# A change to a kernel

A Trainium2 kernel in raw Bass. Each change is traced through the code before it is run; then its result is given, and at the end why.

## The inputs

From the reference program:

~~~python
kernel_name = 'mk_seq_postln_d1_jaxref_r8_59decb'
_drawn_inputs = setup_inputs
def setup_inputs(seed: int=0):
    np.random.seed(seed)
    _w = jnp.asarray
    def _L0_attn_setup():
        import jax, jax.numpy as jnp
        import numpy as np
        B, T, D = (2, 256, 512)
        H, KVH = (32, 8)
        HD = D // H
        key = jax.random.key(seed)
        ks = jax.random.split(key, 5)
        s = 0.02
        return {'x': jax.random.normal(ks[0], (B, T, D), dtype=jnp.float32), 'Wq': jax.random.normal(ks[1], (D, D), dtype=jnp.float32) * s, 'bq': jnp.zeros((D,), dtype=jnp.float32), 'Wk': jax.random.normal(ks[2], (D, KVH * HD), dtype=jnp.float32) * s, 'bk': jnp.zeros((KVH * HD,), dtype=jnp.float32), 'Wv': jax.random.normal(ks[3], (D, KVH * HD), dtype=jnp.float32) * s, 'bv': jnp.zeros((KVH * HD,), dtype=jnp.float32), 'Wo': jax.random.normal(ks[4], (D, D), dtype=jnp.float32) * s, 'bo': jnp.zeros((D,), dtype=jnp.float32)}
    _L0_attn_in = _L0_attn_setup()
    def _L0_ffn_setup():
        import jax, jax.numpy as jnp
        import numpy as np
        HIDDEN = 512
        INTER = 1376
        def _ternary_quantize(w):
            scale = jnp.mean(jnp.abs(w))
            return jnp.clip(jnp.round(w / scale), -1.0, 1.0) * scale
        key = jax.random.key(seed)
        kx, kg, ku, kd = jax.random.split(key, 4)
        x = jax.random.normal(kx, (2, 256, HIDDEN), dtype=jnp.float32)
        w_gate = _ternary_quantize(jax.random.normal(kg, (INTER, HIDDEN), dtype=jnp.float32) * 0.02)
        w_up = _ternary_quantize(jax.random.normal(ku, (INTER, HIDDEN), dtype=jnp.float32) * 0.02)
        w_down = _ternary_quantize(jax.random.normal(kd, (HIDDEN, INTER), dtype=jnp.float32) * 0.02)
        return {'x': x, 'w_gate': w_gate, 'w_up': w_up, 'w_down': w_down}
    _L0_ffn_in = _L0_ffn_setup()
    _d = {'L0_attn_x': _L0_attn_in['x'], 'L0_attn_Wq': _L0_attn_in['Wq'], 'L0_attn_bq': _L0_attn_in['bq'], 'L0_attn_Wk': _L0_attn_in['Wk'], 'L0_attn_bk': _L0_attn_in['bk'], 'L0_attn_Wv': _L0_attn_in['Wv'], 'L0_attn_bv': _L0_attn_in['bv'], 'L0_attn_Wo': _L0_attn_in['Wo'], 'L0_attn_bo': _L0_attn_in['bo'], 'L0_ffn_w_gate': _L0_ffn_in['w_gate'], 'L0_ffn_w_up': _L0_ffn_in['w_up'], 'L0_ffn_w_down': _L0_ffn_in['w_down']}
    _x0 = _d['L0_attn_x']
    _d['L0_attn_x'] = jax.random.normal(jax.random.fold_in(jax.random.key(seed), 1), (4, 256, 512), dtype=_x0.dtype)
    del _x0
    return _d
def setup_inputs(seed=0):
    import zlib
    import numpy as np
    out = dict(_drawn_inputs(seed))
    spreads = {'L0_attn_bq': (0.0, 0.8),
     'L0_attn_bk': (0.0, 0.8),
     'L0_attn_bv': (0.0, 0.1),
     'L0_attn_bo': (0.0, 0.1)}
    factors = {'L0_attn_Wq': 8.0, 'L0_attn_Wk': 8.0}
    for name, (base, spread) in spreads.items():
        noise = np.random.default_rng([zlib.crc32(name.encode()), seed]).standard_normal(out[name].shape)
        drawn = base * np.exp(spread * noise) if base else spread * noise
        out[name] = jnp.asarray(drawn.astype(out[name].dtype))
    for name, factor in factors.items():
        out[name] = (out[name] * factor).astype(out[name].dtype)
    return out
~~~

## The kernel

This version passes the check below. Parts that the changes do not touch are left out, as marked.

~~~python
from contextlib import ExitStack
import concourse.bass as bass
from concourse import mybir
ALU = mybir.AluOpType
ACT = mybir.ActivationFunctionType
AX = mybir.AxisListType
F32 = mybir.dt.float32
F32R = mybir.dt.float32r
BF16 = mybir.dt.bfloat16
I16 = mybir.dt.int16
I32 = mybir.dt.int32
P = 128
WARM_UP = 12
BANK = 512
LN_EPS = 1e-5
MASKED = -1e30
ROUND_TO_INT = 1.5 * 2.0 ** 23
TRUNC_OFFSET = 0.5 - 2.0 ** -13
ABS_12_BITS = 0x7FFFF000
def layer(nc, xT, x_tok, w_qkv, b_qkv, w_o, b_o, w_gate_up, w_down, out):
    D, N = xT.shape
    T = 256
    HD = 16
    H = D // HD
    KV = (w_qkv.shape[1] - D) // 2 // HD
    REP = H // KV
    NB = N // T
    TT = N // P
    C = D // P
    I_TILES = w_down.shape[0]
    HALF = N // 2
    TTH = TT // 2
    STEPS = NB * KV
    UNIT = 4
    UH = UNIT * REP
    KVD = KV * HD
    QKV = D + 2 * KVD
    W4 = 4 * HD
    EXTRA = 3 * HD
    LAG2, LAGV, LAGT = 6, 7, 8
    SCALE = float(HD) ** -0.5
    assert REP == 4 and C == 4 and T == 2 * P and QKV == 768
    ctx = ExitStack()
    with ctx:
        def keep(name, shape, dt):
            return ctx.enter_context(nc.sbuf_tensor(name, shape, dt))
        def sem(name):
            return ctx.enter_context(nc.semaphore(name))
        bank = [ctx.enter_context(nc.psum_tensor(f"bank{i}", [P, BANK], F32)) for i in range(8)]
        identity = keep("identity", [P, P], F32)
        identity_bf = keep("identity_bf", [P, P], BF16)
        later_keys = keep("later_keys", [P, REP, P], BF16)
        early_queries = keep("early_queries", [P, REP, P], BF16)
        bo_rows = keep("bo_rows", [P, D], F32)
        stats = keep("stats", [P, 2, 6], F32)
        mean_var = keep("mean_var", [P, TT, 2], F32)
        std = keep("std", [P, TT], F32)
        rstd = keep("rstd", [P, TT], F32)
        shift = keep("shift", [P, TT], F32)
        eps_col = keep("eps_col", [P, 1], F32)
        zeros = keep("zeros", [P, BANK], BF16)
        def in_turn(stack):
            return lambda name, shape, dt: stack.enter_context(nc.sbuf_tensor(name, shape, dt))
        with ExitStack() as first:
            sb = in_turn(first)
            o_tok = sb("o_tok", [P, TT, D], F32)
            with ExitStack() as attention:
                sb = in_turn(attention)
                wh = sb("wqkv_hi", [P, C, QKV], F32R)
                wl = sb("wqkv_lo", [P, C, QKV], F32R)
                xh = sb("xT_hi", [P, C, HALF], F32R)
                xl = sb("xT_lo", [P, C, HALF], F32R)
                qkv_rows = sb("qkv_rows", [P, 2, QKV], F32)
                q_stack = sb("q_stack", [P, 2, H, W4], F32)
                k_stack = sb("k_stack", [P, 2, KV, W4], F32)
                bqkv_rows = sb("bqkv_rows", [P, QKV], F32)
                QT = sb("QT", [P, H // 2, HALF], F32R)
                KT = sb("KT", [P, 2, KV, HALF], F32R)
                v_ones = sb("v_ones", [P, TT, KV, 2 * HD], F32)
                probs = sb("probs", [P, 2, 3, REP, P], F32)
                neg_max = sb("neg_max", [P, 2, 2, UH], F32)
                max_rows = sb("max_rows", [UH, 2, 2, T], F32R)
                o_cols = sb("o_cols", [P, 2, T], F32)
                inv_sum = sb("inv_sum", [P, 2, REP], F32)
                w_raw = sb("wqkv_raw", [P, C, QKV], F32)
                x_raw = sb("xT_raw", [P, C, HALF], F32)
            with ExitStack() as projection:
                sb = in_turn(projection)
                wo_raw = sb("wo_raw", [P, C, D], F32)
                woh = sb("wo_hi", [P, C, D], F32R)
                wol = sb("wo_lo", [P, C, D], F32R)
        with ExitStack() as ffn:
            sb = in_turn(ffn)
            wdh = sb("w_down_hi", [P, I_TILES, D], F32R)
            wdl = sb("w_down_lo", [P, I_TILES, D], F32R)
            x1 = sb("x1", [P, TT, D], F32)
            oh = sb("oT_hi", [P, 2, C, P], F32R)
            ol = sb("oT_lo", [P, 2, C, P], F32R)
            gu_raw = sb("gate_up_raw", [P, 2, 2, C, P], F32)
            wd_raw = sb("w_down_raw", [P, 2, D], F32)
            y = sb("y", [P, 2, D], F32)
            x1h = sb("x1T_hi", [P, C, N], F32R)
            x1l = sb("x1T_lo", [P, C, N], F32R)
            inter_q = sb("inter_q", [P, I_TILES, N], F32R)
            silu_g = sb("silu_g", [P, 2, BANK], F32)
            val = sb("val", [P, 2, BANK], F32)
            mag = sb("mag", [P, 2, BANK], F32)
            floor_mag = sb("floor_mag", [P, 2, BANK], I16)
            sign = sb("sign", [P, 2, BANK], BF16)
            q_int = sb("q_int", [P, 2, BANK], BF16)
            guh = sb("gate_up_hi", [P, 2, 2, C, P], F32R)
            gul = sb("gate_up_lo", [P, 2, 2, C, P], F32R)
        w_in = [sem(f"w_in{c}") for c in range(C)]
        x_in = [sem(f"x_in{c}") for c in range(C)]
        x_batch1_in, x2_in = sem("x_batch1_in"), sem("x2_in")
        bias_in, max_in, wo_in, x1_in = sem("bias_in"), sem("max_in"), sem("wo_in"), sem("x1_in")
        raw_in = [sem("raw_in0"), sem("raw_in1")]
        stored = [sem("stored0"), sem("stored1")]
        consts, zeroed, zeros_set = sem("consts"), sem("zeroed"), sem("zeros_set")
        w_hi, w_lo, x_hi, x_lo, x2_lo = sem("w_hi"), sem("w_lo"), sem("x_hi"), sem("x_lo"), sem("x2_lo")
        q_done, kv_done = sem("q_done"), sem("kv_done")
        q_biased, kv_biased = sem("q_biased"), sem("kv_biased")
        q_hi, k_hi, q_lo, k_lo, v_in = sem("q_hi"), sem("k_hi"), sem("q_lo"), sem("k_lo"), sem("v_in")
        stack_t = sem("stack_t")
        t_act, t_dve = sem("t_act"), sem("t_dve")
        s0_done, s1_done, max0, max1 = sem("s0_done"), sem("s1_done"), sem("max0"), sem("max1")
        max_t, max_hi, max_lo = sem("max_t"), sem("max_hi"), sem("max_lo")
        st_done, exp_done, pv_done = sem("st_done"), sem("exp_done"), sem("pv_done")
        o_out, o_t, sum_inv, o_norm = sem("o_out"), sem("o_t"), sem("sum_inv"), sem("o_norm")
        wo_hi, wo_lo, x_bo = sem("wo_is_hi"), sem("wo_is_lo"), sem("x_bo")
        ot_done, ot_hi, ot_lo, wo_done = sem("ot_done"), sem("ot_hi"), sem("ot_lo"), sem("wo_done")
        y_done, var_done, std_done, x1_done = sem("y_done"), sem("var_done"), sem("std_done"), sem("x1_done")
        x1_t, x1_hi, x1_lo = sem("x1_t"), sem("x1_hi"), sem("x1_lo")
        gu_hi, gu_lo, wd_hi, wd_lo = sem("gu_hi"), sem("gu_lo"), sem("wd_hi"), sem("wd_lo")
        gate_done, up_done, silu_done, val_done = sem("gate_done"), sem("up_done"), sem("silu_done"), sem("val_done")
        sign_done, inter_done = sem("sign_done"), sem("inter_done")
        down_done, dmag_done, dsign_done = sem("down_done"), sem("dmag_done"), sem("dsign_done")
        var2_done, std2_done, out_done = sem("var2_done"), sem("std2_done"), sem("out_done")
        shift_done, last_out_done = sem("shift_done"), sem("last_out_done")
        dve_step = sem("dve_step")
        TR = H // 2 // 4 + 1
        def copied_by(tt):
            if tt in (2, 3):
                return (0, 1, 2, 3, TR - 1), (TR - 1,)
            return ((1, 3, TR - 1), (0, 2, TR - 1)) if tt >= TTH else ((0, 2, TR - 1), (1, 3, TR - 1))
        def copies(engine, tt, j=TR - 1):
            return sum(len(copied_by(t)[engine]) for t in range(tt)) + copied_by(tt)[engine].index(j) + 1
        qkv_behind = {3: 4, 4: 5}
        stacks_behind = {0: 2, 2: 3}
        for b in range(2, NB):
            for k in range(2):
                if b > 2:
                    qkv_behind[KV * b - 7 + k] = 2 * b + k
                stacks_behind[KV * b - 3 + k] = 2 * b + k
        assert LAG2 <= KV - 2
        GU_AT = range(STEPS - 2, STEPS)
        WO_AT = range(STEPS - 2 - C, STEPS - 2)
        project_behind = {STEPS + 1 + k: k for k in range(TT - 2)}
        def at(s):
            return s // KV, s % KV, s // KV % (NB // 2)
        def qkv_banks(tt):
            return {1: (3, 4), 2: (5, 6), 3: (3, 4), 4: (3, 4), 5: (5, 6)}.get(tt, (0, 1))
        def ring(tt):
            return (5, 6, 7) if tt in (1, 2, 3) else (1, 2, 0)
        def ot_bank(tt):
            return 7 if tt == TT - 1 else 0
        def down_part(n):
            if n < TT - 1:
                return n, 0, slice(0, D), bank[4 + n % 4][:, :]
            half = n - (TT - 1)
            return TT - 1, half, slice(half * D // 2, (half + 1) * D // 2), bank[(7, 3)[half]][:, 0:D // 2]
        PAIRED = (I_TILES - 1) // 2
        def out_of_bank(copy, tt, j, done, half):
            tok = slice(tt % TTH * P, tt % TTH * P + P)
            src = bank[ring(tt)[j % 3]][:, :].rearrange("p (k q) -> p k q", k=4)
            if j < TR - 1:
                copy(QT[:, 4 * j:4 * j + 4, tok], src).then_inc(done, 1)
            else:
                keys = slice(W4 * half, W4 * half + W4)
                copy(KT[0:W4, 0, half:KV:2, tok], src[keys])
                copy(KT[W4:P, 1, half:KV:2, tok], src[keys]).then_inc(done, 1)
        block = ctx.enter_context(nc.Block())
        @block.sync
        def _(sp):
            for c in range(C):
                sp.dma_start(w_raw[:, c, :], w_qkv[c * P:(c + 1) * P, :]).then_inc(w_in[c], 16)
                sp.dma_start(x_raw[:, c, 0:T], xT[c * P:(c + 1) * P, 0:T]).then_inc(x_in[c], 16)
            sp.dma_start(x_raw[:, :, T:HALF], xT[:, T:HALF].rearrange("(c p) n -> p c n", p=P)).then_inc(x_batch1_in, 16)
            sp.dma_start(bqkv_rows[:, :], b_qkv.partition_broadcast(P)).then_inc(bias_in, 16)
            sp.dma_start(bo_rows[:, :], b_o.partition_broadcast(P)).then_inc(bias_in, 16)
            sp.wait_ge(x_lo, C + 1)
            sp.wait_ge(x_hi, C + 1)
            sp.dma_start(x_raw[:, :, :], xT[:, HALF:N].rearrange("(c p) n -> p c n", p=P)).then_inc(x2_in, 16)
            def maxima(u):
                b, g0 = u * UNIT // KV, u * UNIT % KV
                cols = slice(b % 2 * T, b % 2 * T + T)
                sp.wait_ge(max_lo, u + 1)
                sp.wait_ge(max_hi, u + 1)
                for j in range(2):
                    for r in range(2):
                        row = W4 * j + EXTRA + r
                        sp.dma_start(QT[row:row + 1, 2 * g0:2 * g0 + UH // 2, cols].bitcast(F32),
                                     max_rows[j:UH:2, u % 2, r, :].bitcast(F32)).then_inc(max_in, 16)
            for u in range(STEPS // UNIT - 2):
                maxima(u)
            sp.wait_ge(stack_t, TR * TT)
            def weights(t, slot):
                sp.dma_start(gu_raw[:, slot], w_gate_up[t]).then_inc(raw_in[slot], 16)
                sp.dma_start(wd_raw[:, slot], w_down[t]).then_inc(raw_in[slot], 16)
            weights(0, 0)
            weights(1, 1)
            for u in range(STEPS // UNIT - 2, STEPS // UNIT):
                maxima(u)
            with sp.Fori(1, PAIRED) as i:
                for k in range(2):
                    for split in (gu_hi, gu_lo, wd_hi, wd_lo):
                        sp.wait_ge(split, 2 * i + (k - 1))
                    weights(2 * i + k, k)
            for split in (gu_hi, gu_lo, wd_hi, wd_lo):
                sp.wait_ge(split, I_TILES - 2)
            weights(I_TILES - 1, 0)
            for tt in range(TT):
                if tt < TT - 1:
                    sp.wait_ge(out_done, tt + 1)
                else:
                    sp.wait_ge(last_out_done, 1)
                sp.dma_start(out[tt * P:(tt + 1) * P, :], y[:, tt % 2, :]).then_inc(stored[tt % 2], 16)
            for k in range(2):
                sp.wait_ge(stored[k], 16 * TT // 2)
        @block.gpsimd
        def _(pool):
            nc.gpsimd.memset(zeros[:, :], 0.0).then_inc(zeros_set, 1)
            nc.gpsimd.memset(identity[:, :], 0.0).then_inc(zeroed, 1)
            nc.gpsimd.memset(identity_bf[:, :], 0.0).then_inc(zeroed, 1)
            nc.gpsimd.memset(later_keys[:, :, :], 0.0).then_inc(zeroed, 1)
            nc.gpsimd.memset(early_queries[:, :, :], 0.0).then_inc(zeroed, 1)
            pool.wait_ge(zeroed, 4)
            for m in (identity, identity_bf):
                nc.gpsimd.affine_select(out=m[:, :], in_=m[:, :], compare_op=ALU.not_equal, fill=1.0, base=0,
                                        pattern=[[-1, P]], channel_multiplier=1).then_inc(consts, 1)
            for m, sign_of_key in ((later_keys, -1), (early_queries, 1)):
                nc.gpsimd.affine_select(out=m[:, :, :], in_=m[:, :, :], compare_op=ALU.is_ge, fill=MASKED, base=0,
                                        pattern=[[0, REP], [sign_of_key, P]],
                                        channel_multiplier=-sign_of_key).then_inc(consts, 1)
            nc.gpsimd.memset(q_stack[:, :, :, EXTRA:W4], 0.0).then_inc(consts, 1)
            nc.gpsimd.memset(k_stack[:, :, :, EXTRA:EXTRA + 2], 1.0).then_inc(consts, 1)
            nc.gpsimd.memset(k_stack[:, :, :, EXTRA + 2:W4], 0.0).then_inc(consts, 1)
            nc.gpsimd.memset(eps_col[:, :], LN_EPS).then_inc(consts, 1)
            nc.gpsimd.memset(v_ones[:, :, :, HD:2 * HD], 1.0).then_inc(consts, 1)
            pool.wait_ge(consts, 9)
            nc.gpsimd.memset(KT[W4:P, 0, :, :].bitcast(F32), 0.0).then_inc(consts, 1)
            pool.wait_ge(consts, 10)
            nc.gpsimd.memset(KT[0:W4, 1, :, :].bitcast(F32), 0.0).then_inc(consts, 1)
            pool.wait_ge(consts, 11)
            def stack_lo(tt):
                par = tt % 2
                pool.wait_ge(q_hi, tt + 1)
                q = qkv_rows[:, par, 0:D].rearrange("p (h d) -> p h d", d=HD)
                nc.gpsimd.tensor_tensor(q_stack[:, par, :, 2 * HD:EXTRA].bitcast(F32R), q,
                                        q_stack[:, par, :, 0:HD], ALU.subtract).then_inc(q_lo, 1)
                pool.wait_ge(k_hi, tt + 1)
                k = qkv_rows[:, par, D:D + KVD].rearrange("p (h d) -> p h d", d=HD)
                nc.gpsimd.tensor_tensor(k_stack[:, par, :, HD:2 * HD].bitcast(F32R), k,
                                        k_stack[:, par, :, 0:HD], ALU.subtract).then_inc(k_lo, 1)
            for tt in range(TT):
                stack_lo(tt)
                if tt == TTH - 1:
                    for c in range(C):
                        pool.wait_ge(x_hi, C + 1 + c + 1)
                        nc.gpsimd.tensor_tensor(xl[:, c, :], x_raw[:, c, :], xh[:, c, :].bitcast(F32),
                                                ALU.subtract).then_inc(x2_lo, 1)
            for c in range(C):
                pool.wait_ge(wo_hi, c + 1)
                nc.gpsimd.tensor_tensor(wol[:, c, :], wo_raw[:, c, :], woh[:, c, :].bitcast(F32),
                                        ALU.subtract).then_inc(wo_lo, 1)
            pool.wait_ge(x1_in, 16)
            pool.wait_ge(bias_in, 32)
            for tt in range(TT):
                nc.gpsimd.tensor_tensor(x1[:, tt, :], x1[:, tt, :], bo_rows[:, :], ALU.add).then_inc(x_bo, 1)
            def gate_up_lo(t, slot):
                pool.wait_ge(gu_hi, t + 1)
                nc.gpsimd.tensor_tensor(gul[:, slot], gu_raw[:, slot], guh[:, slot].bitcast(F32),
                                        ALU.subtract).then_inc(gu_lo, 1)
            def down_lo(t, slot):
                pool.wait_ge(wd_hi, t + 1)
                nc.gpsimd.tensor_tensor(wdl[:, t, :], wd_raw[:, slot, :], wdh[:, t, :].bitcast(F32),
                                        ALU.subtract).then_inc(wd_lo, 1)
            for split_lo in (gate_up_lo, down_lo):
                for t in range(2):
                    split_lo(t, t)
            with pool.Fori(1, PAIRED) as i:
                for k in range(2):
                    gate_up_lo(2 * i + k, k)
                    down_lo(2 * i + k, k)
            gate_up_lo(I_TILES - 1, 0)
            down_lo(I_TILES - 1, 0)
        @block.tensor
        def _(pe):
            def mm(out, lhsT, rhs, start, stop, shared=False):
                return nc.tensor.matmul(out, lhsT, rhs, start=start, stop=stop, skip_group_check=shared)
            def wait_copied(tt, j=TR - 1):
                if j in copied_by(tt)[0]:
                    pe.wait_ge(t_act, copies(0, tt, j))
                if j in copied_by(tt)[1]:
                    pe.wait_ge(t_dve, copies(1, tt, j))
            def qkv(*tiles):
                parts = ((slice(0, D), q_done), (slice(D, QKV), kv_done))
                for c in range(C):
                    if 0 in tiles:
                        pe.wait_ge(w_hi, c + 1)
                        pe.wait_ge(w_lo, c + 1)
                        pe.wait_ge(x_hi, c + 1)
                        pe.wait_ge(x_lo, c + 1)
                    if 2 in tiles and c == 0:
                        pe.wait_ge(x_hi, C + 1)
                        pe.wait_ge(x_lo, C + 1)
                    if TTH in tiles:
                        pe.wait_ge(x_hi, C + 1 + c + 1)
                        pe.wait_ge(x2_lo, c + 1)
                    for tt in tiles:
                        tok = slice(tt % TTH * P, tt % TTH * P + P)
                        for part, (cols, done) in enumerate(parts):
                            o = bank[qkv_banks(tt)[part]][:, 0:cols.stop - cols.start]
                            mm(o, xh[:, c, tok], wh[:, c, cols], c == 0, False)
                            mm(o, xh[:, c, tok], wl[:, c, cols], False, False)
                            last = mm(o, xl[:, c, tok], wh[:, c, cols], False, c == C - 1)
                            if c == C - 1:
                                last.then_inc(done, 1)
            def transpose_stacks(tt):
                par = tt % 2
                for j in range(TR):
                    if j == 0:
                        pe.wait_ge(q_lo, tt + 1)
                    if j >= 3:
                        wait_copied(tt, j - 3)
                    if j == TR - 1:
                        pe.wait_ge(k_lo, tt + 1)
                    for k in range(4):
                        if j < TR - 1:
                            src = q_stack[:, par, 2 * (4 * j + k):2 * (4 * j + k) + 2, :].rearrange("p h r -> p (h r)")
                        else:
                            src = k_stack[:, par, 2 * k:2 * k + 2, :].rearrange("p h r -> p (h r)")
                        last = nc.tensor.transpose(bank[ring(tt)[j % 3]][:, k * P:(k + 1) * P], src, identity[:, :])
                    last.then_inc(stack_t, 1)
            def scores0(s):
# ... lines 346 to 348 left out
                if qkv_behind.get(s - 1, 0) >= 6:
                    pe.wait_ge(q_biased, qkv_behind[s - 1] + 1)
                if stacks_behind.get(s - 1, 0) >= TTH:
                    wait_copied(stacks_behind[s - 1], 2)
                if g == 0:
# ... lines 354 to 360 left out
            def scores1(s):
                b, g, bh = at(s)
                if qkv_behind.get(s - 1, 0) >= 6:
                    pe.wait_ge(kv_biased, qkv_behind[s - 1] + 1)
                if stacks_behind.get(s - 1, 0) >= TTH:
                    wait_copied(stacks_behind[s - 1], 3)
                    wait_copied(stacks_behind[s - 1])
# ... lines 368 to 374 left out
            def transpose_maxima(u):
                pe.wait_ge(max1, 2 * UNIT * (u + 1))
                pe.wait_ge(max0, UNIT * (u + 1))
                if o_transposed[0]:
                    pe.wait_ge(o_norm, o_transposed[0])
                elif u == 0:
                    wait_copied(TTH - 1)
                for qt in range(2):
                    last = nc.tensor.transpose(bank[7][0:UH, qt * P:(qt + 1) * P], neg_max[:, u % 2, qt, :], identity[:, :])
                last.then_inc(max_t, 1)
# ... lines 385 to 402 left out
            def pv(s):
                b, g, bh = at(s)
                pe.wait_ge(exp_done, 3 * (s + 1))
                if s:
                    pe.wait_ge(o_out, s)
                for j in range(REP):
                    mm(bank[6][32 * j:32 * j + 32, 0:T], v_ones[:, 2 * b, g, :], probs[:, s % 2, 0:3:2, j, :], True, False, True)
                for j in range(REP):
                    last = mm(bank[6][32 * j:32 * j + 32, P:T], v_ones[:, 2 * b + 1, g, :], probs[:, s % 2, 1, j, :],
                              False, True, True)
                last.then_inc(pv_done, 1)
            o_transposed, max_transposed = [0], [0]
            def transpose_o(s):
                pe.wait_ge(o_out, s + 1)
                pe.wait_ge(max_lo, max_transposed[0])
                if s:
                    pe.wait_ge(o_norm, s)
                for qt in range(2):
                    last = nc.tensor.transpose(bank[7][:, qt * P:(qt + 1) * P], o_cols[:, s % 2, qt * P:(qt + 1) * P],
                                               identity[:, :])
                last.then_inc(o_t, 1)
                o_transposed[0] = s + 1
            def transpose_ot(tt):
                if tt == TT - 1:
                    pe.wait_ge(ot_lo, tt - 1)
                elif tt:
                    pe.wait_ge(ot_lo, tt)
                else:
                    pe.wait_ge(max0, STEPS)
                    pe.wait_ge(max1, 2 * STEPS)
# ... lines 433 to 439 left out
            def project(tt):
                pe.wait_ge(ot_hi, tt + 1)
                pe.wait_ge(ot_lo, tt + 1)
                if tt >= 2:
                    pe.wait_ge(y_done, tt - 1)
                o = bank[1 + tt % 2][:, :]
                for c in range(C):
                    mm(o, oh[:, tt % 2, c, :], woh[:, c, :], c == 0, False)
                    mm(o, oh[:, tt % 2, c, :], wol[:, c, :], False, False)
                    last = mm(o, ol[:, tt % 2, c, :], woh[:, c, :], False, c == C - 1)
                last.then_inc(wo_done, 1)
            def transpose_x1(tt):
                pe.wait_ge(x1_done, tt + 1)
                if tt == 0:
                    pe.wait_ge(exp_done, 3 * STEPS)
                    pe.wait_ge(o_out, STEPS)
                if tt >= 4:
                    pe.wait_ge(x1_lo, tt - 3)
                for c in range(C):
                    last = nc.tensor.transpose(bank[3 + tt % 4][:, c * P:(c + 1) * P], x1[:, tt, c * P:(c + 1) * P],
                                               identity[:, :])
                last.then_inc(x1_t, 1)
            pe.wait_ge(zeros_set, 1)
            for _ in range(WARM_UP):
                mm(bank[7][:, :], zeros[:, 0:P], zeros[:, :], True, True)
            qkv(0, 1)
# ... lines 466 to 473 left out
            qkv(3)
            for i in range(STEPS + LAGT):
                behind = max(qkv_behind.get(i - 1, 0), stacks_behind.get(i - 1, 0)) >= TTH and i > LAG2
                if i < STEPS:
                    scores0(i)
                    if behind:
                        scores_t(i - LAG2)
                    scores1(i)
                if i and i % UNIT == 0 and i < STEPS:
                    transpose_maxima(i // UNIT - 1)
                    max_transposed[0] = i // UNIT
                if LAG2 <= i < STEPS + LAG2 and not behind:
                    scores_t(i - LAG2)
                if i == STEPS:
                    transpose_maxima(i // UNIT - 1)
                    max_transposed[0] = i // UNIT
                if LAGV <= i < STEPS + LAGV:
                    pv(i - LAGV)
                if i == STEPS:
                    transpose_ot(0)
                if i == STEPS + LAGT - 1:
                    transpose_x1(0)
                if i >= LAGT:
                    transpose_o(i - LAGT)
                if i in project_behind and project_behind[i] + 1 < TT - 2:
                    transpose_ot(project_behind[i] + 1)
                if i in qkv_behind:
# ... lines 501 to 503 left out
                    elif qkv_behind[i] == 4:
                        pe.wait_ge(kv_biased, 4)
                    else:
                        wait_copied(3)
                    qkv(qkv_behind[i])
                if i in stacks_behind:
                    tt = stacks_behind[i]
                    if tt >= TTH:
                        pe.wait_ge(max0, i + 1)
                        pe.wait_ge(max1, 2 * (i + 1))
                    else:
                        wait_copied(tt - 1)
                    transpose_stacks(tt)
# ... lines 517 to 538 left out
            def transpose_second_half():
                for tt in range(TTH, TT):
                    transpose_x1(tt)
            for k in range(4):
                if k < 2:
                    pe.wait_ge(x1_hi, TTH * (k + 1))
                    pe.wait_ge(x1_lo, TTH * (k + 1))
                if k == 0:
                    pe.wait_ge(ot_lo, TT)
# ... lines 548 to 550 left out
                if k % 2 == 0:
                    pe.wait_ge(gu_hi, k // 2 + 1)
                    pe.wait_ge(gu_lo, k // 2 + 1)
                gate_up(k, None, transpose_second_half if k == 0 else None)
            with pe.Fori(1, PAIRED) as i:
                for k in range(4):
# ... lines 557 to 567 left out
            for n in range(TT + 1):
# ... lines 569 to 572 left out
                for t in range(I_TILES):
                    if n % TTH == 0 and t >= I_TILES - 2:
                        pe.wait_ge(inter_done, min(2 * t + 1 + n // TTH, 2 * I_TILES))
                    mm(o, inter_q[:, t, tok], wdh[:, t, cols], t == 0, False)
                    last = mm(o, inter_q[:, t, tok], wdl[:, t, cols], False, t == I_TILES - 1)
                last.then_inc(down_done, 1)
        @block.scalar
        def _(act):
            def split_x(chunks, tok):
                nc.scalar.copy(xh[:, chunks, tok], x_raw[:, chunks, tok]).then_inc(x_hi, 1)
# ... lines 583 to 589 left out
            def stack_hi(tt):
                par = tt % 2
                if tt >= 2:
                    act.wait_ge(stack_t, TR * (tt - 1))
                else:
                    act.wait_ge(consts, 11)
                act.wait_ge(q_biased, tt + 1)
# ... lines 597 to 603 left out
            def copy_stacks(tt):
                for j in copied_by(tt)[0]:
                    act.wait_ge(stack_t, TR * tt + j + 1)
                    out_of_bank(nc.scalar.copy, tt, j, t_act, 0)
            def o_hi(tt):
                act.wait_ge(ot_done, tt + 1)
                if tt >= 2:
                    act.wait_ge(wo_done, tt - 1)
                nc.scalar.copy(oh[:, tt % 2].rearrange("p c q -> p (c q)"), bank[ot_bank(tt)][:, :]).then_inc(ot_hi, 1)
            def probabilities(e):
                p = probs[:, e % 2]
                for a in range(3):
# ... lines 616 to 618 left out
                    if a < 2:
                        dst = p[:, 0:3:2, a:REP:2, :].rearrange("p c h q -> p h c q")
                        src = bank[3 + a][:, :].rearrange("p (h c q) -> p h c q", h=2, c=2)
                    else:
                        dst = p[:, 1].rearrange("p (c a) q -> p a c q", a=2)
                        src = bank[5][:, :].rearrange("p (a c q) -> p a c q", a=2, c=2)
                    nc.scalar.activation(dst, src, ACT.Exp, scale=SCALE).then_inc(exp_done, 1)
            def copy_o(e):
                act.wait_ge(pv_done, e + 1)
                if e >= 2:
                    act.wait_ge(o_t, e - 1)
                nc.scalar.copy(o_cols[:, e % 2, :], bank[6][:, 0:T]).then_inc(o_out, 1)
            def split_gate_up(slot, free=None):
                if free is not None:
                    act.wait_ge(up_done, free)
                nc.scalar.copy(guh[:, slot], gu_raw[:, slot]).then_inc(gu_hi, 1)
            def deviation(first, last, var, done):
                act.wait_ge(var, last)
                nc.scalar.activation(std[:, first:last], mean_var[:, first:last, 1], ACT.Sqrt,
                                     bias=eps_col[:, 0:1]).then_inc(done, 1)
# ... lines 639 to 643 left out
            stack_hi(3)
            for i in range(STEPS + LAGT):
                if i in project_behind:
                    o_hi(project_behind[i])
                if LAG2 <= i < STEPS + LAG2:
                    probabilities(i - LAG2)
                if i == STEPS + LAGV - 1:
                    deviation(0, TTH, var_done, std_done)
                if LAGV <= i < STEPS + LAGV:
                    copy_o(i - LAGV)
                if i in qkv_behind:
                    stack_hi(qkv_behind[i])
# ... lines 656 to 660 left out
                if i == 0:
                    act.wait_ge(x2_in, 16)
                    act.wait_ge(kv_done, TTH)
                    for c in range(C):
                        split_x(c, slice(0, HALF))
# ... lines 666 to 672 left out
            def x1_high(tt):
                act.wait_ge(x1_t, tt + 1)
                nc.scalar.copy(x1h[:, :, tt * P:(tt + 1) * P],
                               bank[3 + tt % 4][:, :].rearrange("p (c q) -> p c q", c=C)).then_inc(x1_hi, 1)
            act.wait_ge(o_out, STEPS)
            for tt in range(TT - 2, TT):
                o_hi(tt)
            for tt in range(TTH):
                x1_high(tt)
            deviation(TTH, TT, var_done, std_done)
            for tt in range(TTH, TT):
                x1_high(tt)
            def split_down(t, slot):
                nc.scalar.copy(wdh[:, t, :], wd_raw[:, slot, :]).then_inc(wd_hi, 1)
            def silu_sign(k, unit):
                act.wait_ge(gate_done, unit + 1)
                if not (isinstance(unit, int) and unit < 2):
                    act.wait_ge(inter_done, unit - 1)
                nc.scalar.activation(silu_g[:, k % 2, :], bank[2 * k][:, :], ACT.Silu, scale=1.0 / 128).then_inc(silu_done, 1)
                act.wait_ge(val_done, unit + 1)
                nc.scalar.activation(sign[:, k % 2, :], val[:, k % 2, :], ACT.Sign).then_inc(sign_done, 1)
# ... lines 694 to 730 left out
        def _(dve):
            steps = [0]
            def then(ins, base=0):
                ins.then_inc(dve_step, 1)
                steps[0] += 1
                dve.wait_ge(dve_step, base + steps[0])
            def split_x(n, chunks, tok):
                dve.wait_ge(x_hi, n + 1)
                nc.vector.tensor_tensor(xl[:, chunks, tok], x_raw[:, chunks, tok], xh[:, chunks, tok].bitcast(F32),
                                        ALU.subtract).then_inc(x_lo, 1)
# ... lines 741 to 760 left out
            def copy_stacks(tt):
                if tt == 0:
                    dve.wait_ge(consts, 11)
                for j in copied_by(tt)[1]:
                    dve.wait_ge(stack_t, TR * tt + j + 1)
                    out_of_bank(nc.vector.tensor_copy, tt, j, t_dve, 1)
            def maxima0(s):
                u, v = s // UNIT % 2, s % UNIT
                if s // UNIT >= 2 and v == 0:
                    dve.wait_ge(max_t, s // UNIT - 1)
                dve.wait_ge(s0_done, s + 1)
                nc.vector.tensor_reduce(neg_max[:, u, 0, REP * v:REP * (v + 1)],
                                        bank[0][:, :].rearrange("p (h k) -> p h k", h=REP),
                                        AX.X, ALU.max, negate=True).then_inc(max0, 1)
            def maxima1(s):
                u, v = s // UNIT % 2, s % UNIT
                for a in range(2):
                    dve.wait_ge(s1_done, 2 * s + a + 1)
                    nc.vector.tensor_reduce(neg_max[:, u, 1, REP * v + 2 * a:REP * v + 2 * a + 2],
                                            bank[1 + a][:, :].rearrange("p (h k) -> p h k", h=2),
                                            AX.X, ALU.max, negate=True).then_inc(max1, 1)
            def split_maxima(m):
                dve.wait_ge(max_t, m + 1)
                if m >= 2:
                    dve.wait_ge(max_in, 64 * (m - 1))
                nc.vector.tensor_copy(max_rows[:, m % 2, 0, :], bank[7][0:UH, 0:T]).then_inc(max_hi, 1)
                dve.wait_ge(max_hi, m + 1)
                nc.vector.tensor_tensor(max_rows[:, m % 2, 1, :], bank[7][0:UH, 0:T],
                                        max_rows[:, m % 2, 0, :].bitcast(F32), ALU.subtract).then_inc(max_lo, 1)
            def normalise_o(e):
                b, g, _ = at(e)
                o = bank[7][:, 0:2 * P].rearrange("p (t h r) -> p t h r", t=2, h=REP)
                dve.wait_ge(o_t, e + 1)
                nc.vector.reciprocal(inv_sum[:, :, :], o[:, :, :, HD]).then_inc(sum_inv, 1)
                dve.wait_ge(sum_inv, e + 1)
                nc.vector.tensor_tensor(
                    o_tok[:, 2 * b:2 * b + 2, g * REP * HD:(g + 1) * REP * HD].rearrange("p t (h d) -> p t h d", d=HD),
                    o[:, :, :, 0:HD], inv_sum[:, :, :].unsqueeze(3).to_broadcast([P, 2, REP, HD]),
                    ALU.mult).then_inc(o_norm, 1)
            def o_lo(tt):
                dve.wait_ge(ot_hi, tt + 1)
                nc.vector.tensor_tensor(ol[:, tt % 2].rearrange("p c q -> p (c q)"), bank[ot_bank(tt)][:, :],
                                        oh[:, tt % 2].rearrange("p c q -> p (c q)").bitcast(F32),
                                        ALU.subtract).then_inc(ot_lo, 1)
            def add_residual(tt):
                dve.wait_ge(wo_done, tt + 1)
                dve.wait_ge(x_bo, tt + 1)
                nc.vector.tensor_tensor(x1[:, tt, :], bank[1 + tt % 2][:, :], x1[:, tt, :], ALU.add).then_inc(y_done, 1)
            def attention_moments(tt):
                dve.wait_ge(y_done, tt + 1)
                moments(x1[:, tt, :], tt, var_done)
            def moments(y, n, done):
                then(nc.vector.bn_stats(stats[:, 0, :], y))
                nc.vector.bn_aggr(mean_var[:, n, :], stats[:, 0, :]).then_inc(done, 1)
            def normalise(dst, y, n, done):
                nc.vector.tensor_scalar(dst, y, mean_var[:, n, 0:1], rstd[:, n:n + 1],
                                        ALU.subtract, ALU.mult).then_inc(done, 1)
            def low_x1(n):
                tok = slice(n * P, (n + 1) * P)
                dve.wait_ge(x1_hi, n + 1)
                nc.vector.tensor_tensor(x1l[:, :, tok], bank[3 + n % 4][:, :].rearrange("p (c q) -> p c q", c=C),
                                        x1h[:, :, tok].bitcast(F32), ALU.subtract).then_inc(x1_lo, 1)
# ... lines 823 to 826 left out
            bias_qkv(3)
            for i in range(STEPS + LAGT):
                if i < STEPS:
                    maxima0(i)
# ... lines 831 to 834 left out
                if i < STEPS:
                    maxima1(i)
                if i == STEPS + LAGT - 2:
                    dve.wait_ge(std_done, 1)
                    then(nc.vector.reciprocal(rstd[:, 0:TTH], std[:, 0:TTH]))
                    normalise(x1[:, 0, :], x1[:, 0, :], 0, x1_done)
                if i >= LAGT:
                    normalise_o(i - LAGT)
                if i == STEPS + LAGT - 2:
                    normalise(x1[:, 1, :], x1[:, 1, :], 1, x1_done)
                if i in qkv_behind:
# ... lines 846 to 848 left out
                if i - 1 in project_behind and project_behind[i - 1] < TT - 3:
                    add_residual(project_behind[i - 1])
                    attention_moments(project_behind[i - 1])
            for tt in range(2, TTH):
                normalise(x1[:, tt, :], x1[:, tt, :], tt, x1_done)
            o_lo(TT - 2)
            o_lo(TT - 1)
            add_residual(TT - 3)
            for tt in range(TTH):
                low_x1(tt)
            attention_moments(TT - 3)
# ... lines 860 to 862 left out
            dve.wait_ge(std_done, 2)
            then(nc.vector.reciprocal(rstd[:, TTH:TT], std[:, TTH:TT]))
            for tt in range(TTH, TT):
                normalise(x1[:, tt, :], x1[:, tt, :], tt, x1_done)
            for tt in range(TTH, TT):
                low_x1(tt)
            def magnitude(k, src, cols=slice(0, BANK)):
                return nc.vector.tensor_scalar(mag[:, k, cols].bitcast(I32), src.bitcast(I32), ABS_12_BITS, None,
                                               ALU.bitwise_and)
            def floor_magnitude(k, base=0, cols=slice(0, BANK)):
                then(nc.vector.tensor_scalar(floor_mag[:, k, cols], mag[:, k, cols], TRUNC_OFFSET, 128.0, ALU.subtract, ALU.min), base)
            def quantise(k, t, unit, base=0):
                dve.wait_ge(up_done, unit + 1)
                dve.wait_ge(silu_done, unit + 1)
                nc.vector.tensor_tensor(val[:, k % 2, :], silu_g[:, k % 2, :], bank[2 * k + 1][:, :], ALU.mult).then_inc(val_done, 1)
                dve.wait_ge(val_done, unit + 1)
                then(magnitude(k % 2, val[:, k % 2, :]), base)
                floor_magnitude(k % 2, base)
                dve.wait_ge(sign_done, unit + 1)
                then(nc.vector.tensor_tensor(q_int[:, k % 2, :], floor_mag[:, k % 2, :], sign[:, k % 2, :], ALU.mult), base)
                nc.vector.tensor_scalar(inter_q[:, t, k % 2 * HALF:(k % 2 + 1) * HALF], q_int[:, k % 2, :], 127.0, 128.0,
                                        ALU.min, ALU.mult).then_inc(inter_done, 1)
# ... lines 885 to 887 left out
            PER_PAIR = 4 * 3
# ... lines 889 to 925 left out
def kernel(L0_attn_x, L0_attn_Wq, L0_attn_bq, L0_attn_Wk, L0_attn_bk, L0_attn_Wv, L0_attn_bv, L0_attn_Wo, L0_attn_bo,
# ... lines 927 to 937 left out
    def inner_tiles(w):
        padded = np.zeros((tiles * P, width), w.dtype)
        padded[:inner] = w
        return padded.reshape(tiles, P, chunks, P).transpose(0, 3, 2, 1)
    down_t = np.zeros((tiles * P, width), down.dtype)
    down_t[:inner] = down.T
# ... lines 944 to 955 left out
    args = [nc.dram_tensor(name, a.shape, mybir.dt.from_np(a.dtype), kind="ExternalInput").ap() for name, a in arrays.items()]
    args.append(nc.dram_tensor("out", x_tok.shape, mybir.dt.from_np(x_tok.dtype), kind="ExternalOutput").ap())
    layer(nc, *args)
    got = run_bass_kernel_spmd(nc, [arrays], core_ids=[0]).results[0]["out"]
    return got.reshape(x.shape)
~~~

## The check

Each version is built for the chip and then run in the instruction-level simulator with its race detector on. The run must end, and the outputs must be finite and agree with the reference within bounds. A version can fail by a data race, a semaphore race, a deadlock, NaN or inf, wrong values, a read of memory that it has not written, or a refusal by the build. The simulator fills memory that was never written with NaN and refuses most reads of bytes that still belong to an earlier tile. The race detector takes semaphore waits and drains, with what follows from them, as order. Queue order serves between TensorE's matmuls and transposes, except in the row-tile case below; on another engine it does not order a compute instruction's write after an earlier compute instruction's read, whatever the distance. It also counts as data races, when nothing orders them, two engines on one PSUM bank and 32-partition quadrant, reads included; two matmuls from different row tiles of one tiling mode into one bank and quadrant; and two Pool instructions in which different Q7 cores both read or both write the same 16 partitions, the cores being counted from each operand's start partition. A wait on an engine's compute instruction covers its earlier compute instructions. Most reads of SBUF or PSUM bytes last written under another tensor's name are refused, padding included.

## Change 1, to the kernel above

~~~diff
--- before.py
+++ after.py
@@ -37,7 +37,7 @@
     QKV = D + 2 * KVD
     W4 = 4 * HD
     EXTRA = 3 * HD
-    LAG2, LAGV, LAGT = 6, 7, 8
+    LAG2, LAGV, LAGT = 5, 6, 7
     SCALE = float(HD) ** -0.5
     assert REP == 4 and C == 4 and T == 2 * P and QKV == 768
     ctx = ExitStack()
~~~

### Trace

1. The diff has one hunk. `LAG2, LAGV, LAGT = 6, 7, 8` becomes `5, 6, 7`. It moves scores_t, pv and transpose_o one trip earlier relative to scores0/scores1 on PE, and likewise probabilities, copy_o and normalise_o. `STEPS + LAGT` shrinks from 40 to 39 trips (NB = 4, KV = 8, STEPS = 32). Touched: banks 3-7, `max_in`, `exp_done`, `o_out`, `o_t`, `o_norm`, `project_behind`, `qkv_behind`, `stacks_behind`. Shapes stay.

2. Tables. `qkv_behind = {3: 4, 4: 5}` plus, for b = 3, 17: 6 and 18: 7. `stacks_behind = {0: 2, 2: 3}` plus 13: 4, 14: 5, 21: 6, 22: 7. None depends on the lags. The assertion `LAG2 <= KV - 2` gives 5 <= 6, true. `project_behind` = {33..38: 0..5}, also unchanged, and the last trip is now 38 rather than 39.

3. Does the shorter loop drop a project entry? `range(39)` reaches 38, so `o_hi(5)` and, on PE, the project for 5 still run at i = 38. DVE uses `i - 1 in project_behind and project_behind[i - 1] < TT - 3`: values under 5 need i up to 38 (project 4 at i - 1 = 37). `add_residual(4)` therefore runs at i = 38; 5 follows after the loop. All keys survive.

4. Does attention output reach transposes in time? At trip i PE issues `transpose_o(i - 7)`, then `transpose_ot(project_behind[i] + 1)`. Token tiles 2b and 2b+1 need steps 8b..8b+7. At i = 33 tile 1 needs step 7; at i = 37, tile 5 needs step 23, long past. Tiles 6 and 7 need step 31, which is transposed at i = 38, before the after-loop transposes. The earlier lag only advances them.

5. Deviation on ScalarE: `i == STEPS + LAGV - 1` is 37, formerly 38. It calls `deviation(0, TTH, var_done, std_done)` and waits `var_done >= 4`. DVE makes var_done for tile k at trip i = 34 + k, so tile 3 comes at i = 37, near the trip's end. Formerly ACT waited at 38, after `o_hi(5)` and `probabilities(32)` were past. Now at 37 it comes after `o_hi(4)` and before `copy_o(31)`.

6. What does DVE need up to var_done 4? In trip 37, before `attention_moments(3)`: the printed `if i == STEPS + LAGT - 2` is also 37 (formerly 38). There DVE executes `dve.wait_ge(std_done, 1)` first, before the trip's `add_residual(3)`. Does that close a cycle?

7. Formerly, i = 38: std_done wait came after trip 37, where project_behind[36] = 3 gave add_residual(3) and the fourth var_done. So 4 was available. Now at i = 37 DVE has completed trip 36, where project_behind[35] = 2 gave `attention_moments(2)`, so var_done = 3. The wait for std_done comes in trip 37 ahead of `add_residual(project_behind[36])`, that is tile 3.

8. Who else increments var_done? `moments(x1[:, tt, :], tt, var_done)` through attention_moments only, among the printed lines: tiles 0-4 inside the loop, TT - 3 = 5 after it, and the rest in omitted lines that follow it. In the loop the omitted lines 831 to 834 lie between `maxima0` and `maxima1`, and of 846 to 848 the first sits under `if i in qkv_behind`, whose keys end at 18. Lines 831-834 would follow maxima0 and are probably split_maxima; their contents cannot be seen, but the printed add_residual call for tile 3 is itself after the wait.

9. Who else increments std_done? `deviation(0, TTH, ...)` and the later `deviation(TTH, TT, ...)`, which waits var_done 8 after the loop. Its Sqrt increments only after `act.wait_ge(var, last)` with last = TTH = 4 (TT = 8, N = 1024).

10. The cycle: DVE waits std_done >= 1; ScalarE waits var_done >= 4; the fourth var_done increment is in DVE's own queue behind that wait. Neither advances. DVE's queue is in order, so no reordering saves it.

11. Remaining places. Earlier scores_t(0) at i = 5: transpose_maxima(0) is issued at i = 4, so its maxima can reach QT by DMA; `max_in` waits are in omitted lines of scores_t. At unit end, scores_t(4u) at i = 4u + 5 follows transpose_maxima(u) at 4u + 4. That order holds for the last unit: transpose at i = 32, scores_t(28) at 33. transpose_x1(0) at `STEPS + LAGT - 1` = 38 comes after x1_done 1, itself behind the blocked wait. pv, copy_o and transpose_o keep their mutual lag of one.

12. Weighing: the wait order in trip 37 hangs on every schedule, as printed lines show. Data hazards from the earlier banks would rest on unseen waits. The forecast is a deadlock between DVE and ScalarE over `std_done` and `var_done`.

Verdict before the run: it deadlocks (chance of passing: 4 in 100).

### Result

The version deadlocked.

~~~text
DeadlockException: Deadlock detected!
simulate(): machine quiescent with 13 timeline(s) still parked — deadlock:
  Core 0: DVE waits for ACT, ACT waits for DVE.
  The program has branches, so an instruction said to be still to come may never run.
  Core 0: DVE is stuck at I-3908 (Reciprocal, kernel.py:839): std_done (Sem161) is 0 and must be >= 1. ACT I-3172 (Activation, kernel.py:637) would add 1, but ACT is stuck at it; 1 more instruction would add to it.
  Core 0: ACT is stuck at I-3172 (Activation, kernel.py:637): var_done (Sem160) is 3 and must be >= 4. DVE I-3922 (BNStatsAggregate, kernel.py:814) would add 1, but comes 8 instructions after I-3908, where DVE is stuck; 4 more instructions would add to it.
  Core 0: PE i
~~~

## Trying a fix

Steps 7 and 10 hold: DVE's Reciprocal finds `std_done` at 0, needing 1; ACT's Activation finds `var_done` at 3, needing 4. The PE line is cut. Tile 3's moments must precede DVE's wait, so its block moves to `STEPS + LAGT - 1`. PE also needs bank 5 guarded against tile 5.

~~~diff
--- before.py
+++ after.py
@@ -483,4 +483,7 @@
                     transpose_maxima(i // UNIT - 1)
                     max_transposed[0] = i // UNIT
+                if i == LAG2:
+                    pe.wait_ge(q_biased, 6)
+                    pe.wait_ge(kv_biased, 6)
                 if LAG2 <= i < STEPS + LAG2 and not behind:
                     scores_t(i - LAG2)
@@ -835,5 +838,5 @@
                 if i < STEPS:
                     maxima1(i)
-                if i == STEPS + LAGT - 2:
+                if i == STEPS + LAGT - 1:
                     dve.wait_ge(std_done, 1)
                     then(nc.vector.reciprocal(rstd[:, 0:TTH], std[:, 0:TTH]))
@@ -841,5 +844,5 @@
                 if i >= LAGT:
                     normalise_o(i - LAGT)
-                if i == STEPS + LAGT - 2:
+                if i == STEPS + LAGT - 1:
                     normalise(x1[:, 1, :], x1[:, 1, :], 1, x1_done)
                 if i in qkv_behind:
~~~

DVE's trip 37 now supplies the fourth `var_done`; ACT's trip 37 then supplies `std_done` for DVE's trip 38, where PE's `transpose_x1(0)` gets `x1_done`. `scores_t(0)`, now at trip 5, writes bank 5, from which DVE reads tile 5's queries. The added waits for 6 are met by DVE's likely `bias_qkv(5)` in trip 4, so they should close no cycle. Left-out counts tied to the old lags remain the risk. Chance of passing: 77 in 100.

The patched version passed the check.

The run confirms that the moved DVE block ends the cycle with lags 5, 6, 7 kept; it was not run on a chip. The patch cures the fault; the normalisation of tiles 0 and 1 stays in trip 38, where it was at lags 6, 7, 8. The need for "bank 5 guarded" was a guess at left-out lines: no run showed a race there or tested the two waits alone, so they may be more order than needed.

## Why change 1 failed

The rule is that an increment queued behind a wait that needs it, in the same engine's queue, can never arrive; it comes from the code and the message. With lags 6, 7, 8 both checks fell in trip 38, after tile 3's moments in trip 37, and that order protected these lines. The Trainium skill's page on TensorE gives ScalarE and VectorE strict FIFO queues, so a chip should hang too (inferred, not run).

The trace in hindsight. Step 7 decided the case, and step 10 drew the cycle from it.

Step 5 is false where it says "after `o_hi(5)` and `probabilities(32)` were past": the guard `LAG2 <= i < STEPS + LAG2` gave a last call of `probabilities(31)`, in trip 37 at the old lags, so trip 38 had none. This does not touch the finding.

Step 8's "probably split_maxima" was a guess about omitted lines, and step 3's PE project for tile 5 and step 11's `max_in` waits also rested on them. The message settles step 8's doubt: the next adder comes 8 instructions after the stuck DVE instruction, and 4 more follow (tiles 4 to 7).

The patched version ran clean at lags 5, 6, 7, so the other moved steps bring no fault that the check finds. Bank 5 in trip 5 drew no report without the added waits either: change 1's run went on to trip 37.

To carry over. When a pipeline lag changes, recompute every trip number derived from it against tables that do not use it, and check that each wait still comes after the increments in its own engine's queue that it needs, directly or through another engine's wait.
